# A change to a kernel

A Trainium2 kernel in raw Bass. Each change is traced through the code before it is run; then its result is given, and at the end why.

## The inputs

From the reference program:

~~~python
kernel_name = 'mk_prb_d1_jaxref_r4_0c5936'
_drawn_inputs = setup_inputs
def setup_inputs(seed: int=0):
    np.random.seed(seed)
    _w = jnp.asarray
    def _L0_attn_setup():
        import jax, jax.numpy as jnp
        import numpy as np
        HIDDEN = 512
        KEY = 512
        EPS = 1e-05
        key = jax.random.key(seed)
        k1, k2, k3 = jax.random.split(key, 3)
        B, S = (4, 512)
        x = jax.random.normal(k1, (B, S, HIDDEN), dtype=jnp.float32)
        bq = 1.0 / np.sqrt(HIDDEN)
        qkv = jax.random.uniform(k2, (HIDDEN, KEY * 3), minval=-bq, maxval=bq, dtype=jnp.float32)
        bo = 1.0 / np.sqrt(KEY)
        o_proj = jax.random.uniform(k3, (KEY, HIDDEN), minval=-bo, maxval=bo, dtype=jnp.float32)
        gamma = jnp.ones((HIDDEN,), dtype=jnp.float32)
        beta = jnp.zeros((HIDDEN,), dtype=jnp.float32)
        return {'x': x, 'qkv': qkv, 'o_proj': o_proj, 'gamma': gamma, 'beta': beta}
    _L0_attn_in = _L0_attn_setup()
    def _L0_ffn_setup():
        import jax, jax.numpy as jnp
        import numpy as np
        def _sparsify_2to4(h):
            B, S, I = h.shape
            g = h.reshape(B, S, I // 4, 4)
            a = jnp.abs(g)
            _, idx = jax.lax.top_k(a, 2)
            pos = jnp.arange(4)
            mask = (pos == idx[..., 0:1]) | (pos == idx[..., 1:2])
            return (g * mask.astype(g.dtype)).reshape(B, S, I)
        key = jax.random.key(seed)
        k1, k2, k3, k4 = jax.random.split(key, 4)
        B, S, H, I = (4, 512, 512, 2048)
        x = jax.random.normal(k1, (B, S, H), dtype=jnp.float32)
        w_gate = jax.random.normal(k2, (H, I), dtype=jnp.float32) / np.sqrt(H)
        w_up = jax.random.normal(k3, (H, I), dtype=jnp.float32) / np.sqrt(H)
        w_down = jax.random.normal(k4, (I, H), dtype=jnp.float32) / np.sqrt(I)
        return {'x': x, 'w_gate': w_gate, 'w_up': w_up, 'w_down': w_down}
    _L0_ffn_in = _L0_ffn_setup()
    _d = {'L0_attn_x': _L0_attn_in['x'], 'L0_attn_qkv': _L0_attn_in['qkv'], 'L0_attn_o_proj': _L0_attn_in['o_proj'], 'L0_attn_gamma': _L0_attn_in['gamma'], 'L0_attn_beta': _L0_attn_in['beta'], 'L0_ffn_w_gate': _L0_ffn_in['w_gate'], 'L0_ffn_w_up': _L0_ffn_in['w_up'], 'L0_ffn_w_down': _L0_ffn_in['w_down']}
    _x0 = _d['L0_attn_x']
    _d['L0_attn_x'] = jax.random.normal(jax.random.fold_in(jax.random.key(seed), 1), (1, 2048, 512), dtype=_x0.dtype)
    del _x0
    return _d
def setup_inputs(seed=0):
    import zlib
    import numpy as np
    out = dict(_drawn_inputs(seed))
    spreads = {'L0_attn_gamma': (1.0, 0.6), 'L0_attn_beta': (0.0, 0.526)}
    factors = {'L0_attn_qkv': 3.124, 'L0_attn_o_proj': 2.993}
    for name, (base, spread) in spreads.items():
        noise = np.random.default_rng([zlib.crc32(name.encode()), seed]).standard_normal(out[name].shape)
        drawn = base * np.exp(spread * noise) if base else spread * noise
        out[name] = jnp.asarray(drawn.astype(out[name].dtype))
    for name, factor in factors.items():
        out[name] = (out[name] * factor).astype(out[name].dtype)
    return out
~~~

## The kernel

This version passes the check below. Parts that the changes do not touch are left out, as marked.

~~~python
import concourse.bass as bass
from concourse import mybir
from contextlib import ExitStack
ALU = mybir.AluOpType
ACT = mybir.ActivationFunctionType
AX = mybir.AxisListType
F32 = mybir.dt.float32
F32R = mybir.dt.float32r
BF16 = mybir.dt.bfloat16
P = 128
W = 512
EPS = 1e-5
MASKED = -3.0e38
A11, A12, A22, S3, S1, S2, S4 = range(7)
B11, B21, B22, T1, T2, T3, T4 = range(7)
NOP = 7
def attention_ffn(nc, x, x_t, qkv_t, o_proj, gamma, beta, w_units, w_down, out):
    _, S, D = x.shape
    KT = D // P
    NT = S // P
    NCH = S // W
    TC = W // P
    G = 4
    NJ = w_down.shape[0] // (G * P)
    SCALE = float(D) ** -0.5
# ... lines 26 to 33 left out
    row_stats_dram = nc.dram_tensor("row_stats", (NCH, 4, TC, P), F32, kind="Internal").ap()
    xn_dram = nc.dram_tensor("xn_t", (NCH, KT, P, W), F32, kind="Internal").ap()
    resid_dram = nc.dram_tensor("resid", (NT, P, D), F32, kind="Internal").ap()
    NQ = 2 * NJ
    N_Q = 2 * NQ
    ND = N_Q
    wop_dram = nc.dram_tensor("w_operands", (NQ, P, 4 * 2 * NOP * P), F32, kind="Internal").ap()
    def fills(kind, n):
        return [(kind, n, k) for k in range(KT)]
# ... lines 43 to 51 left out
    hi, lo = ([fills(kind, m) for m in range(4)] for kind in ("split_hi", "split_lo"))
# ... lines 53 to 61 left out
    before = {3: [z_round[1][0]]}
# ... lines 63 to 83 left out
              9: xh_pre[3],
              10: xh[3][2:4],
              13: fills("w_hi", 0)[0:2],
              14: [*fills("w_hi", 0)[2:4], *fills("w_lo", 0)[2:4]]}
    for i in range(NT):
        steps += [*before.get(i, []), ("head", i, 0)]
        if i >= 1:
            steps.append(("rows_store", i - 1, 0))
        steps += between.get(i, [])
        if i + 1 < NT:
            steps.append(("scores", i + 1, 0))
            if i < 8:
                steps.append(exp[i + 1])
        steps += [*beside.get(i, []), ("attend", i, 0), *behind.get(i, []), ("rows", i, 0)]
        if i + 1 < NT:
            steps.append(("rows_load", i + 1, 0))
    def key_tiles(i):
        return [range(g, min(g + TC, i + 1)) for g in range(0, i + 1, TC)]
    HEAD = 2
    turn_no, prod_no, split_no, group_no = {}, {}, {}, {}
    def groups_of(kind, i):
        ng = len(key_tiles(i))
        return range(0, min(HEAD, ng)) if kind == "head" else range(HEAD, ng)
    for kind, n, k in steps:
        if kind == "row_turn":
            turn_no[kind, n] = len(turn_no)
        elif kind in ("head", "attend"):
            for g in groups_of(kind, n):
                turn_no["probs", n, g] = len(turn_no)
                group_no[n, g] = len(group_no)
        elif kind == "scores":
            for g in range(len(key_tiles(n))):
                prod_no[kind, n, g] = len(prod_no)
        elif kind in ("qk_weight", "vo_weight", "z", "v"):
            prod_no[kind, n, k] = len(prod_no)
            split_no[kind, n, k] = len(split_no)
    PROD_RING, TURN_RING, PT_RING = 4, 3, 2
    with ExitStack() as ctx:
        def sem(name):
            return ctx.enter_context(nc.semaphore(name))
        KB = 1024
        base = (nc.sbuf_base + 31) // 32 * 32
        def at(name, offset, shape, dt):
            return nc.alloc_sbuf_tensor_at(name, shape, dt, offset=base + offset)
        bank = [ctx.enter_context(nc.psum_tensor(f"bank{b}", [P, W], F32)) for b in range(8)]
        prod_bank, turn_bank, o_bank = bank[0:4], bank[4:7], bank[7]
        row_bank = [bank[6], bank[7], bank[0], bank[1]]
        def product_bank(no):
            return bank[no] if KT <= no < 2 * KT else prod_bank[no % PROD_RING]
        def products_ahead(no):
            return 0 if no < 2 * KT else no - 2 * KT + 1 if no < 3 * KT else no - PROD_RING + 1
        xT_hi = [at(f"xT_hi{c}", 8 * c * KB, [P, KT, W], F32R) for c in range(NCH)]
        xT_lo = [at(f"xT_lo{c}", (32 + 8 * c) * KB, [P, KT, W], F32R) for c in range(NCH)]
        xt_raw = [[at(f"xt_raw{c}_{h}", o * KB, [P, 2, W], F32) for h, o in enumerate(pair)]
                  for c, pair in enumerate(((112, 116), (16, 20), (24, 28), (120, 124)))]
        xh_raw = [at(f"xh_raw{c}", (32 + 8 * c) * KB, [P, KT, W], F32) for c in range(NCH)]
        v_hi = [at(f"v_hi{c}", (64 + 8 * c) * KB, [P, TC, D], F32R) for c in range(NCH)]
        v_lo = [at(f"v_lo{c}", (96 + 8 * c) * KB, [P, TC, D], F32R) for c in range(NCH)]
        mu_hi, mu_lo = at("mu_hi", 128 * KB, [P, KT, W], F32R), at("mu_lo", 136 * KB, [P, KT, W], F32R)
        vo_hi, vo_lo = at("vo_hi", 144 * KB, [P, KT, W], F32R), at("vo_lo", 152 * KB, [P, KT, W], F32R)
        zg_hi, zg_lo = at("zg_hi", 160 * KB, [P, KT, W], F32R), at("zg_lo", 168 * KB, [P, KT, W], F32R)
        raw = at("raw", 176 * KB, [P, 2, G * W], F32)
        rows = at("rows", 192 * KB, [P, 2, W], F32)
        pT_hi, pT_lo = at("pT_hi", 196 * KB, [P, PT_RING, W], F32R), at("pT_lo", 200 * KB, [P, PT_RING, W], F32R)
        first_raw = at("first_raw", 144 * KB, [P, 2, G * W], F32)
        xw = [at(f"xw{i}", o * KB, [P, TC, D], F32) for i, o in enumerate((80, 120))]
        rows_wide = at("rows_wide", 88 * KB, [P, 4, TC, P], F32)
        spread = [at(f"spread{c}", o * KB, [P, 4, W], F32) for c, o in enumerate((48, 24, 56, 88))]
        warm = at("warm", 160 * KB, [P, W], BF16)
        X_hi = [at(f"X_hi{o}", 8 * o * KB, [P, 2, W], F32R) for o in range(NOP)]
        X_lo = [at(f"X_lo{o}", (8 * o + 4) * KB, [P, 2, W], F32R) for o in range(NOP)]
        b12_apart, b22_apart, t1_apart = (at(name, 8 * o * KB, [P, 2, W], F32) for name, o in (("b12_apart", B11), ("b22_apart", T2), ("t1_apart", T3)))
# ... lines 156 to 176 left out
        small_end = [204 * KB]
        def small(name, cols, dt=F32):
            o = small_end[0]
            n = 1
            for c in cols:
                n *= c
            small_end[0] += (4 * n + 31) // 32 * 32
            return at(name, o, [P, *cols], dt)
# ... lines 185 to 212 left out
        prod_full, prod_hi, prod_free = sem("prod_full"), sem("prod_hi"), sem("prod_free")
# ... lines 214 to 229 left out
        PICK = 11
        X_ORDER = (B11, B21, T2, T3, T1, B22, T4)
        F_P1, F_P2, F_P6, F_P7, F_P5, F_P3, F_P4, FILLS = 1, 2, 3, 4, 5, 6, 7, 7
        block = ctx.enter_context(nc.Block())
        def w_raw(m, k):
            return (raw if m < 2 else first_raw)[:, m % 2, k * W:(k + 1) * W]
        def sums_at(q, m):
            return wsum_early[:, m, :, :] if q == 1 else wsum[q % 2][:, m, 1, :, :]
        def sum_at(q, o):
            return wsum_early[:, :, o, :] if q == 1 else wsum[q % 2][:, :, 1, o, :]
        def row_over(c, row):
            return spread[c][:, row:row + 1, :].broadcast_to((P, 2, W))
        def X_order(p):
            return X_ORDER if p == 0 else (B11, B21, T2, T1, B22, T4, T3)
        def a_tile(n, r):
            return hid_a[(2 * n + r) % 6]
        def b_tile(n, r):
            return hid_b[(2 * n + r) % 8]
        def unit_of(d, r):
            n = 2 * (d // 2) + r // 2
            return a_tile(n, r % 2) if d % 2 == 0 else b_tile(n, r % 2)
        down_half = [*range(ND - 2), ND - 1, ND - 2]
        def dw_at(j):
            return dw if j < ND // 2 - 1 else dw_last
        def dw_raw_at(j):
            return dw_raw if j < ND // 2 - 1 else dw_last_raw
        def mag_at(i):
            return mag if i < ND - 3 else mag_apart if i == ND - 3 else last_mag[i - (ND - 2)]
        def hs_hi_at(i):
            return hs_hi if i < ND - 2 else last_hi[i - (ND - 2)]
        def hs_lo_at(i):
            return hs_lo if i < ND - 2 else last_lo[i - (ND - 2)]
        def down_bank(i, t):
            return bank[((6, 7, 2, 3), (6, 7, 2, 3), (0, 1, 4, 5))[i - (ND - 3)][t] if i >= ND - 3 else 6 + (TC * i + t) % 2]
        def added_no(i, t):
            return TC * (i if i < ND - 2 else i - 1) + t + 1
        def a_free(n):
            return G * (2 * ((n - 3) // 2) + 1) if n >= 3 else 0
        def b_free(n):
            return G * (2 * ((n - 4) // 2) + 2) if n >= 4 else 0
        @block.sync
        def _(sp):
# ... lines 272 to 282 left out
            def load_xt(c):
                for h in range(2):
                    sp.dma_start(xt_raw[c][h][:], xt_chunks[c][:, 2 * h:2 * h + 2, :]).then_inc(xt_loaded[c], 16)
# ... lines 286 to 289 left out
            def load_set(q):
                for m in range(4):
                    sp.dma_start(sums_at(q, m)[:, 0:4, :], w_units[4 * q + m]).then_inc(w_raw_loaded[q % 2][m], 16)
            def flat(q):
                return wset[q % 2][:].bitcast(F32).rearrange("p m h o i -> p (m h o i)")
            def store_set(q):
                sp.wait_ge(w_op_ready, 4 * q + 4)
                sp.dma_start(wop_dram[q], flat(q)).then_inc(set_stored[q % 2], 16)
            def load_made(n):
                q = n % NQ
                sp.wait_ge(set_stored[q % 2], 16 * (NQ // 2))
                sp.dma_start(flat(n), wop_dram[q]).then_inc(set_loaded[n % 2], 16)
            def load_X(dst, loaded, k0, c):
                sp.dma_start(dst[:], xn_dram[c, k0:k0 + 2].rearrange("k p w -> p k w")).then_inc(loaded, 16)
            def load_down(j):
                for h in range(2):
                    sp.dma_start(dw_raw_at(j)[:, h, 1, :, :], down_units[j % NJ, h]).then_inc(dw_loaded[h], 16)
            for kind, n, k in steps:
# ... lines 308 to 310 left out
                elif kind == "xt_load":
                    if n == 1:
                        sp.wait_ge(prod_full, prod_no["qk_weight", 0, KT - 1] + 1)
                    elif n == 2:
                        sp.wait_ge(xn_ready[1], 2)
                    else:
                        sp.wait_ge(stats_ready, NCH)
                    load_xt(n)
                elif kind == "row_store":
# ... lines 320 to 328 left out
                elif kind == "w_load":
                    sp.wait_ge(prod_full, prod_no["z", NCH - 1, KT - 1] + 1)
                    sp.wait_ge(prod_full, prod_no["v", NCH - 1, KT - 1] + 1)
                    load_set(0)
            sp.wait_ge(prod_full, len(prod_no))
            for c in (0, 1):
                sp.wait_ge(xn_stored[c], 32)
# ... lines 336 to 342 left out
            sp.dma_start(resid_dram[NT - 1], rows[:, (NT - 1) % 2, :]).then_inc(resid_stored, 16)
            sp.wait_ge(group_attended, len(group_no))
            sp.wait_ge(resid_stored, 16 * NT)
            load_down(0)
# ... lines 347 to 401 left out
            def small_step(ins):
                nonlocal done
                done += 1
                ins.then_inc(pool_step, 1)
                pool.wait_ge(pool_step, done)
# ... lines 407 to 413 left out
                    pool.wait_ge(rstd_ready, n + 1)
                    small_step(nc.gpsimd.tensor_tensor(scaled_var[:, own], var, rstd, ALU.mult))
                    small_step(nc.gpsimd.tensor_tensor(norm_var[:, own], scaled_var[:, own], rstd, ALU.mult))
                    small_step(nc.gpsimd.tensor_scalar(norm_var_eps[:, own], norm_var[:, own], EPS, None, ALU.add))
                    nc.gpsimd.tensor_tensor(rstd2[:, own], norm_var_eps[:, own], neg_half[:], ALU.pow).then_inc(rstd2_ready, 1)
        @block.tensor
        def _(pe):
            def three(dst, pairs, **flags):
                for n, ((l_hi, l_lo), (r_hi, r_lo)) in enumerate(pairs):
                    pe.matmul(dst, l_hi, r_hi, start=(n == 0 and flags.get("first", True)), stop=False)
                    pe.matmul(dst, l_hi, r_lo, start=False, stop=False)
                    last = pe.matmul(dst, l_lo, r_hi, start=False, stop=(n == len(pairs) - 1 and flags.get("last", True)))
                return last
            def bank_of_product(no):
                pe.wait_ge(prod_free, products_ahead(no))
                return product_bank(no)
            def cols(t, k, a, b):
                return t[0][:, k, a:b], t[1][:, k, a:b]
            def product(kind, n, k, lhs, a, rhs, width=W):
                no = prod_no[kind, n, k]
                three(bank_of_product(no)[:, 0:width], [(cols(lhs, q, a, a + P), cols(rhs, q, 0, width)) for q in range(KT)]
                      ).then_inc(prod_full, 1)
            def row_bank_free(no):
                if no < TURN_RING - 1:
                    pe.wait_ge(prod_free, 2 * KT)
                elif no == TURN_RING - 1:
                    pe.wait_ge(rows_kept, 4)
            def turn_rows(n):
                no = turn_no["row_turn", n]
                if no >= TURN_RING:
                    pe.wait_ge(turn_free, no - TURN_RING + 1)
                row_bank_free(no)
                pe.wait_ge(scale_ready, n + 1)
                pe.transpose(turn_bank[no % TURN_RING][0:4 * TC, 0:P], row_stat[:, n, :, :, :].rearrange("p v t o -> p (v t o)"),
                             ident[:]).then_inc(turn_full, 1)
            def turn_probs(n, g):
                no = turn_no["probs", n, g]
                dst_bank = turn_bank[no % TURN_RING]
                if no >= TURN_RING:
                    pe.wait_ge(turn_free, no - TURN_RING + 1)
                row_bank_free(no)
                for b, t in enumerate(key_tiles(n)[g]):
                    last = pe.transpose(dst_bank[:, b * P:(b + 1) * P], raw[:, n % 2, t * P:(t + 1) * P], ident[:])
                last.then_inc(turn_full, 1)
            def attend_group(n, g):
                keys, slot = key_tiles(n)[g], group_no[n, g] % PT_RING
                pe.wait_ge(turn_free, turn_no["probs", n, g] + 1)
                three(o_bank[:], [((pT_hi[:, slot, b * P:(b + 1) * P], pT_lo[:, slot, b * P:(b + 1) * P]),
                                   (v_hi[g][:, b, :], v_lo[g][:, b, :])) for b, t in enumerate(keys)],
                      first=(g == 0), last=(g == len(key_tiles(n)) - 1)).then_inc(group_attended, 1)
            def part(of, n, m, q, lhs, left, rhs, right):
                no = prod_no[of, n, m]
                first = q == 0 and left == right == 0
                if first and products_ahead(no):
                    pe.wait_ge(prod_free, products_ahead(no))
                return pe.matmul(product_bank(no)[:], lhs[left][:, q, m * P:(m + 1) * P], rhs[right][:, q, :],
                                 start=first, stop=(q == KT - 1 and right == 1))
            def whole_parts(of, n, q, lhs, rhs):
                for m in range(KT):
                    part(of, n, m, q, lhs, 0, rhs, 0)
                    part(of, n, m, q, lhs, 1, rhs, 0)
                    part(of, n, m, q, lhs, 0, rhs, 1).then_inc(prod_full, 1)
            def weight_round(of, q, left, right):
                lhs, rhs = turned[left], turned[right]
# ... lines 478 to 485 left out
                for m in range(KT):
                    last = part(of, 0, m, q, lhs, 0, rhs, 1)
                    if q == KT - 1:
                        last.then_inc(prod_full, 1)
            def z_round(n, q):
                lhs, rhs = (mu_hi, mu_lo), (xT_hi[n], xT_lo[n])
                pe.wait_ge(prod_free, prod_no["qk_weight", 0, KT - 1] + 1)
                pe.wait_ge(xh_hi_ready, KT * n + q + 1)
                if n == q == 0:
# ... lines 495 to 510 left out
            for kind, n, k in steps:
# ... lines 512 to 514 left out
                    weight_round("vo_weight", k, 2, 3)
                elif kind == "z_round":
                    z_round(n, k)
                elif kind == "row_turn":
                    turn_rows(n)
                elif kind == "x_turn":
                    pe.wait_ge(prod_free, 2 if k == 0 else 2 * KT)
                    for i, row in ((0, 2), (1, 3)) if k == 0 else ((2, 0), (3, 1)):
                        pe.wait_ge(rows_wide_ready, i + 1)
                        for t in range(TC):
                            last = pe.transpose(row_bank[row][:, t * P:(t + 1) * P], rows_wide[:, row, t, :], ident[:])
                        last.then_inc(rows_turned, 1)
                elif kind == "v":
                    pe.wait_ge(prod_free, prod_no["vo_weight", 0, KT - 1] + 1)
                    pe.wait_ge(xh_ready, KT * (n + 1))
                    product(kind, n, k, (xT_hi[n], xT_lo[n]), k * P, (vo_hi, vo_lo))
                elif kind == "scores":
                    pe.wait_ge(prod_free, prod_no["z", n // TC, KT - 1] + 1)
                    for g, keys in enumerate(key_tiles(n)):
                        product(kind, n, g, (zg_hi, zg_lo), n % TC * P, (xT_hi[g], xT_lo[g]), len(keys) * P)
                elif kind == "head":
                    pe.wait_ge(exp_ready, n + 1)
                    for g in groups_of(kind, n):
                        turn_probs(n, g)
                elif kind == "attend":
                    if n >= 1:
                        pe.wait_ge(rows_ready, n)
                    else:
                        pe.wait_ge(rows_kept, 4)
                    pe.wait_ge(prod_free, prod_no["v", n // TC, n % TC] + 1)
                    for g in range(len(key_tiles(n))):
                        if g + HEAD < len(key_tiles(n)):
                            turn_probs(n, g + HEAD)
                        attend_group(n, g)
            pe.wait_ge(prod_free, len(prod_no))
            pe.wait_ge(turn_free, len(turn_no))
            def block_product(m, n, w_op, x_op, dst, first):
                for kt in range(2):
                    u = wset[n % 2][:, 2 * m + kt, :, w_op, :]
                    x_hi, x_lo = X_hi[x_op][:, kt, :], X_lo[x_op][:, kt, :]
                    pe.matmul(dst[:], u[:, 0, :], x_hi, start=(first and kt == 0), stop=False, skip_group_check=True)
                    pe.matmul(dst[:], u[:, 0, :], x_lo, start=False, stop=False, skip_group_check=True)
                    last = pe.matmul(dst[:], u[:, 1, :], x_hi, start=False, stop=(kt == 1), skip_group_check=True)
                last.then_inc(full[m], 1)
            def gate_up(n):
                X, Y, Z = bank[0:2], bank[2:4], bank[4:6]
                new_X = n % NQ == 0
                def X_wait(i):
                    if new_X:
                        pe.wait_ge(X_ready, NOP * (n // NQ) + X_order(n // NQ).index(X_ORDER[i]) + 1)
# ... lines 565 to 601 left out
            def bank_free(i, t):
# ... lines 603 to 606 left out
                elif i == ND - 3:
                    if t == 2:
                        pe.wait_ge(silu_ready, 4 * last + 1)
                    else:
                        pe.wait_ge(hid_ready, 4 * last + 1)
                elif i == ND - 1:
                    if t == 0:
                        pe.wait_ge(silu_ready, 4 * last + 3)
                    elif t == 1:
                        pe.wait_ge(hid_ready, 4 * last + 3)
                    else:
                        pe.wait_ge(summed[t - 2], 2 * last + 2)
            def down_part(i, t, r):
                s_hi, s_lo = hs_hi_at(i)[:, r, t * P:(t + 1) * P], hs_lo_at(i)[r][:, t * P:(t + 1) * P]
                d_h, d_l = dw_at(i // 2)[:, r // 2, 0, r % 2, :], dw_at(i // 2)[:, r // 2, 1, r % 2, :]
                dst = down_bank(i, t)[:]
                pe.matmul(dst, s_hi, d_h, start=(r == 0 and i != ND - 2), stop=False)
                pe.matmul(dst, s_hi, d_l, start=False, stop=False)
                last = pe.matmul(dst, s_lo, d_h, start=False, stop=(r == G - 1 and i != ND - 3))
                if r == G - 1:
                    last.then_inc(down_full, 1)
            def hidden_wait(i, r):
                pe.wait_ge(hs_ready, G * i + r + 1)
                if i % 2 == 0 and r % 2 == 0:
                    pe.wait_ge(dw_ready, i + r // 2 + 1)
            def down(i):
                for t in range(TC):
                    bank_free(i, t)
                    for r in range(G):
                        if t == 0:
                            hidden_wait(i, r)
                        down_part(i, t, r)
            def down_by_hidden(i, some):
                for t in some:
                    bank_free(i, t)
                for r in range(G):
                    if 0 in some:
                        hidden_wait(i, r)
                    for t in some:
                        down_part(i, t, r)
# ... lines 647 to 659 left out
        def _(act):
            def exponentials(n):
                act.wait_ge(max_ready, n + 1)
                probs = raw[:, n % 2, 0:(n + 1) * P]
                nc.scalar.activation(probs, probs, ACT.Exp, bias=neg_max[:, n % 2:n % 2 + 1], scale=SCALE,
                                     accum_out=row_sum[:, n:n + 1]).then_inc(exp_ready, 1)
            def probs_hi(n, g):
                no, gno = turn_no["probs", n, g], group_no[n, g]
                act.wait_ge(turn_full, no + 1)
                if gno >= PT_RING:
                    act.wait_ge(group_attended, gno - PT_RING + 1)
                width = len(key_tiles(n)[g]) * P
                nc.scalar.copy(pT_hi[:, gno % PT_RING, 0:width], turn_bank[no % TURN_RING][:, 0:width]).then_inc(turn_hi, 1)
            def operands_hi(q, m):
                act.wait_ge(w_summed, q + 1)
                if q == 1:
                    act.wait_ge(group_attended, len(group_no))
                nc.scalar.copy(wset[q % 2][:, m, 0, :, :], sums_at(q, m)).then_inc(w_hi, 1)
            def down_hi(j):
                for h in range(2):
                    act.wait_ge(dw_loaded[h], 16 * (j + 1))
                    nc.scalar.copy(dw_at(j)[:, h, 0, :, :], dw_raw_at(j)[:, h, 1, :, :]).then_inc(dw_hi, 1)
            def X_halves(p, some):
                for o in some:
# ... lines 684 to 688 left out
                    if p:
# ... lines 690 to 692 left out
                        elif o == T3:
                            act.wait_ge(X_ready, NOP + X_order(1).index(T1) + 1)
                    nc.scalar.copy(X_hi[o][:], (t1_apart if p and o == T1 else X_raw[o])[:]).then_inc(X_hi_ready, 1)
            exp_done = set()
            for kind, n, k in steps:
# ... lines 698 to 700 left out
                elif kind == "xh":
# ... lines 702 to 706 left out
                    if n == 3 and k == 0:
                        act.wait_ge(xn_stored[2], 32)
                    nc.scalar.activation(xT_hi[n][:, k, :], xh_raw[n][:, k, :], ACT.Identity, bias=beta_t[:, k:k + 1]).then_inc(xh_hi_ready, 1)
                elif kind == "x_turn":
                    act.wait_ge(rows_turned, 2 * k + 2)
# ... lines 712 to 746 left out
            def snapshot(m, n, fill, src, dst, wait_hid, wait_hs):
                act.wait_ge(full[m], FILLS * n + fill)
                if wait_hid:
                    act.wait_ge(hid_ready, wait_hid)
                if wait_hs:
                    act.wait_ge(hs_ready, wait_hs)
                nc.scalar.copy(dst[:], src[:]).then_inc(kept[m], 1)
            def magnitude(i, r):
                nc.scalar.activation(mag_at(i)[:, r, :], unit_of(down_half[i], r)[:], ACT.Abs).then_inc(mag_ready, 1)
            def kept_hi(i, some=range(G)):
                if i == ND - 3:
                    act.wait_ge(down_full, TC * i)
                for r in some:
                    act.wait_ge(picked, G * i + r + 1)
                    nc.scalar.copy(hs_hi_at(i)[:, r, :], unit_of(down_half[i], r)[:]).then_inc(hs_hi_ready, 1)
            def last_silu(n):
                act.wait_ge(summed[0], 2 * n + 2)
                nc.scalar.activation(g_sum[1][:], g_sum[1][:], ACT.Silu).then_inc(silu_ready, 1)
            def gate_seed(n):
                snapshot(0, n, F_P1, bank[0], bank[2], 4 * (n - 1) + 1 if n else 0, 0)
            def up_seed(n):
                snapshot(1, n, F_P1, bank[1], bank[3], 0, 0)
            def magnitudes(i, some=range(G)):
                act.wait_ge(down_full, TC * i)
                for r in some:
                    if r % 2 == 0:
                        act.wait_ge(hid_ready, 4 * (2 * (i // 2) + r // 2 + 1))
                    magnitude(i, r)
# ... lines 775 to 848 left out
        def _(dve):
            made = [0]
            def step(ins):
                made[0] += 1
                ins.then_inc(vec_step, 1)
                return made[0]
            def probs_lo(n, g):
                no = turn_no["probs", n, g]
                width, slot = len(key_tiles(n)[g]) * P, group_no[n, g] % PT_RING
                dve.wait_ge(turn_hi, group_no[n, g] + 1)
                nc.vector.tensor_tensor(pT_lo[:, slot, 0:width], turn_bank[no % TURN_RING][:, 0:width], pT_hi[:, slot, 0:width].bitcast(F32),
                                        ALU.subtract).then_inc(turn_free, 1)
            def sums(q):
                s1, s2, s3, s4, a11, a12, a22 = (sum_at(q, o) for o in (S1, S2, S3, S4, A11, A12, A22))
                for m in range(4):
                    dve.wait_ge(w_raw_loaded[q % 2][m], 16 * (q // 2 + 1))
                nc.vector.tensor_tensor(s1, s3, a22, ALU.add).then_inc(w_step, 1)
                dve.wait_ge(w_step, 3 * q + 1)
                nc.vector.tensor_tensor(s2, s1, a11, ALU.subtract).then_inc(w_step, 1)
                nc.vector.tensor_tensor(s3, a11, s3, ALU.subtract).then_inc(w_step, 1)
                dve.wait_ge(w_step, 3 * q + 3)
                nc.vector.tensor_tensor(s4, a12, s2, ALU.subtract).then_inc(w_summed, 1)
            def operands_lo(q, m):
                dve.wait_ge(w_hi, 4 * q + m + 1)
                nc.vector.tensor_tensor(wset[q % 2][:, m, 1, :, :], sums_at(q, m), wset[q % 2][:, m, 0, :, :].bitcast(F32),
                                        ALU.subtract).then_inc(w_op_ready, 1)
            def down_lo(j):
                for h in range(2):
                    dve.wait_ge(dw_hi, 2 * j + h + 1)
                    nc.vector.tensor_tensor(dw_at(j)[:, h, 1, :, :], dw_raw_at(j)[:, h, 1, :, :], dw_at(j)[:, h, 0, :, :].bitcast(F32),
                                            ALU.subtract).then_inc(dw_ready, 1)
            def X_sum(dst, a, b):
                nc.vector.tensor_tensor(dst[:], a[:], b[:], ALU.subtract).then_inc(X_summed, 1)
            def X_lo_half(p, i):
                o = X_order(p)[i]
                dve.wait_ge(X_hi_ready, NOP * p + i + 1)
                src = t1_apart if p and o == T1 else X_raw[o]
                nc.vector.tensor_tensor(X_lo[o][:], src[:], X_hi[o][:].bitcast(F32), ALU.subtract).then_inc(X_ready, 1)
            def X_first():
                dve.wait_ge(X_loaded[B11], 16)
                dve.wait_ge(b12_loaded, 16)
                X_sum(X_raw[T1], X_raw[T3], X_raw[B11])
            def X_second():
                dve.wait_ge(X_loaded[B22], 16)
                dve.wait_ge(X_summed, 1)
                X_sum(X_raw[T2], X_raw[B22], X_raw[T1])
            def X_third():
                dve.wait_ge(X_loaded[B21], 16)
                dve.wait_ge(X_summed, 2)
                X_sum(X_raw[T4], X_raw[B21], X_raw[T2])
            def X_fourth():
                X_sum(X_raw[T3], X_raw[B22], X_raw[T3])
            def second_T1():
                dve.wait_ge(X_loaded[B11], 32)
                dve.wait_ge(b12_loaded, 32)
                dve.wait_ge(full[1], FILLS * (NQ - 1) + F_P7)
                X_sum(t1_apart, b12_apart, X_raw[B11])
            def second_T2():
                dve.wait_ge(b22_loaded, 16)
                dve.wait_ge(X_summed, 4 + 1)
                X_sum(X_raw[T2], b22_apart, t1_apart)
            def second_T3():
                X_sum(X_raw[T3], b22_apart, b12_apart)
            def second_T4():
                dve.wait_ge(X_loaded[B21], 32)
                dve.wait_ge(X_summed, 4 + 2)
                dve.wait_ge(full[1], FILLS * (NQ - 1) + F_P4)
                X_sum(X_raw[T4], X_raw[B21], X_raw[T2])
            nc.vector.memset(warm[:], 0.0).then_inc(warm_ready, 1)
            for kind, n, k in steps:
# ... lines 919 to 928 left out
                elif kind == "x_stats":
                    dve.wait_ge(vec_step, stats_made)
                    for t in range(TC):
                        last = nc.vector.bn_aggr(mean_var[:, n * TC + t, :], stats[:, t, :])
                    last.then_inc(stats_ready, 1)
                elif kind == "x_scale":
                    dve.wait_ge(rstd2_ready, n + 1)
# ... lines 936 to 943 left out
                    dve.wait_ge(vec_step, done)
                    nc.vector.tensor_tensor(row_stat[:, n, 3, :, 0], shift, rstd2[:, own], ALU.mult).then_inc(scale_ready, 1)
                elif kind == "x_rows":
                    dve.wait_ge(scale_ready, 1)
                    for row in (2, 3) if k == 0 else (0, 1):
                        nc.vector.tensor_scalar(rows_wide[:, row, :, :], row_stat[:, 0, row, :, :].broadcast_to((P, TC, P)), 1.0, None,
                                                ALU.mult).then_inc(rows_wide_ready, 1)
                elif kind == "xh_pre":
                    dve.wait_ge(xt_loaded[n], 32)
# ... lines 953 to 978 left out
                    dve.wait_ge(turn_full, no + 1)
                    if n >= 2:
                        dve.wait_ge(row_stat_stored, 16 * (n - 1))
                    nc.vector.tensor_copy(rows_turned_t[0:4 * TC, :], turn_bank[no % TURN_RING][0:4 * TC, 0:P]).then_inc(turn_free, 1)
                elif kind == "xh":
                    dve.wait_ge(xh_hi_ready, KT * n + k + 1)
                    nc.vector.scalar_tensor_tensor(out=xT_lo[n][:, k, :], in0=xh_raw[n][:, k, :], scalar=beta_t[:, k:k + 1],
                                                   in1=xT_hi[n][:, k, :].bitcast(F32), op0=ALU.add, op1=ALU.subtract).then_inc(xh_ready, 1)
                elif kind in ("qk_weight", "vo_weight", "z", "v"):
                    no = prod_no[kind, n, k]
                    dst_hi, dst_lo = {"qk_weight": (mu_hi, mu_lo), "vo_weight": (vo_hi, vo_lo), "z": (zg_hi, zg_lo),
                                      "v": (v_hi[n], v_lo[n])}[kind]
                    dve.wait_ge(prod_hi, split_no[kind, n, k] + 1)
                    if kind == "v" and n >= 2 and k == 0:
                        dve.wait_ge(xn_stored[0 if n == 2 else n], 32)
                    nc.vector.tensor_tensor(dst_lo[:, k, :], product_bank(no)[:], dst_hi[:, k, :].bitcast(F32),
                                            ALU.subtract).then_inc(prod_free, 1)
                elif kind == "scores":
                    groups, slot, parts = key_tiles(n), n % 2, 0
                    if n >= 2:
                        dve.wait_ge(exp_ready, n - 1)
                    for g, keys in enumerate(groups):
                        no = prod_no[kind, n, g]
                        src = prod_bank[no % PROD_RING]
                        dve.wait_ge(prod_full, no + 1)
                        full_w = len(keys) * P - (P if g == len(groups) - 1 else 0)
                        if full_w:
                            last = nc.vector.tensor_scalar(raw[:, slot, g * W:g * W + full_w], src[:, 0:full_w], 1.0, None, ALU.mult,
                                                           ALU.max, accum_out=part_max[:, slot, parts:parts + 1])
                            parts += 1
                            if g < len(groups) - 1:
                                last.then_inc(prod_free, 1)
                    diagonal = raw[:, slot, n * P:(n + 1) * P]
                    nc.vector.tensor_tensor(diagonal, src[:, full_w:full_w + P], causal[:], ALU.add).then_inc(prod_free, 1)
                    dve.wait_ge(prod_free, prod_no[kind, n, len(groups) - 1] + 1)
                    done = step(nc.vector.reduce_max(part_max[:, slot, parts:parts + 1], diagonal, AX.X))
                    dve.wait_ge(vec_step, done)
                    done = step(nc.vector.reduce_max(row_max[:, slot:slot + 1], part_max[:, slot, 0:parts + 1], AX.X))
                    dve.wait_ge(vec_step, done)
                    nc.vector.tensor_scalar(neg_max[:, slot:slot + 1], row_max[:, slot:slot + 1], -SCALE, None,
                                            ALU.mult).then_inc(max_ready, 1)
                elif kind == "head":
                    for g in groups_of(kind, n):
                        probs_lo(n, g)
                    inverse_made = step(nc.vector.reciprocal(inv_sum[:, n:n + 1], row_sum[:, n:n + 1]))
                elif kind == "attend":
                    if n == NT - 1:
                        X_first()
                        X_second()
                    for g in groups_of(kind, n):
                        probs_lo(n, g)
                        if n == NT - 1 and g == HEAD:
                            X_third()
# ... lines 1032 to 1039 left out
                elif kind == "rows":
                    slot = n % 2
                    dve.wait_ge(rows_loaded[slot], 16 * (n // 2 + 1))
                    rows_scaled = step(nc.vector.tensor_scalar(rows[:, slot, :], rows[:, slot, :], one_rstd[:, n:n + 1],
                                                               neg_mean_rstd[:, n:n + 1], ALU.mult, ALU.add))
                    dve.wait_ge(vec_step, inverse_made)
                    dve.wait_ge(vec_step, rows_scaled)
                    dve.wait_ge(group_attended, group_no[n, len(key_tiles(n)) - 1] + 1)
                    nc.vector.scalar_tensor_tensor(out=rows[:, slot, :], in0=o_bank[:], scalar=inv_sum[:, n:n + 1],
                                                   in1=rows[:, slot, :], op0=ALU.mult, op1=ALU.add).then_inc(rows_ready, 1)
            def add_sum(m, n, src, fill, dst, snaps):
                dve.wait_ge(full[m], FILLS * n + fill)
                dve.wait_ge(kept[m], 3 * n + snaps)
                nc.vector.tensor_tensor(dst[:], src[:], dst[:], ALU.add).then_inc(summed[m], 1)
            def first_hidden(n):
                dve.wait_ge(silu_ready, 4 * n + 1)
                dve.wait_ge(full[1], FILLS * n + F_P2)
                if a_free(n):
                    dve.wait_ge(hs_ready, a_free(n))
                nc.vector.tensor_tensor(a_tile(n, 0)[:], g_sum[0][:], bank[3][:], ALU.mult).then_inc(hid_ready, 1)
            def hidden(n, result, sums, silu, up):
                dve.wait_ge(silu_ready, 4 * n + result)
                if sums:
                    dve.wait_ge(summed[1], 2 * n + sums)
                nc.vector.tensor_tensor(up[:], silu[:], up[:], ALU.mult).then_inc(hid_ready, 1)
            def add_down(i, t):
                no, d = TC * i + t, down_half[i]
                tile = (d % 2) * TC + t
                if i % NQ < 2 and t == 0:
                    dve.wait_ge(acc_loaded, 16 * (i // NQ + 1))
                dve.wait_ge(down_full, no + 1)
                nc.vector.tensor_tensor(acc[:, tile, :], down_bank(i, t)[:], acc[:, tile, :], ALU.add).then_inc(added, 1)
            def first_beats(i):
                dve.wait_ge(mag_ready, G * (i + 1))
                m = mag_at(i)
                nc.vector.tensor_tensor(beats_a[:], m[:, 0:G:2, :], m[:, 1:G:2, :], ALU.is_ge).then_inc(pick_step, 1)
                nc.vector.tensor_tensor(beats_b[:], m[:, 0:2, :], m[:, 2:4, :], ALU.is_ge).then_inc(pick_step, 1)
            def last_beats(i):
                m = mag_at(i)
                nc.vector.tensor_tensor(beats_c[:, 0, :], m[:, 0, :], m[:, 3, :], ALU.is_ge).then_inc(pick_step, 1)
                nc.vector.tensor_tensor(beats_c[:, 1, :], m[:, 1, :], m[:, 2, :], ALU.is_ge).then_inc(pick_step, 1)
# ... lines 1081 to 1093 left out
            def keep(i, r):
                wins, bound, rule = ((pair_sum[:, 0, :], 2.0, ALU.is_ge), (pair_sum[:, 1, :], 1.0, ALU.is_ge),
                                     (beats_b[:, 0, :], 0.0, ALU.is_ge), (beats_b[:, 1, :], 1.0, ALU.is_le))[r]
                h = unit_of(down_half[i], r)
                nc.vector.scalar_tensor_tensor(out=h[:], in0=wins, scalar=bound, in1=h[:], op0=rule, op1=ALU.mult).then_inc(picked, 1)
            def kept_lo(i, r):
                dve.wait_ge(hs_hi_ready, G * i + r + 1)
                nc.vector.tensor_tensor(hs_lo_at(i)[r][:], unit_of(down_half[i], r)[:], hs_hi_at(i)[:, r, :].bitcast(F32),
                                        ALU.subtract).then_inc(hs_ready, 1)
            def last_block(n):
                add_sum(0, n, bank[4], F_P4, g_sum[1], 3)
                add_sum(1, n, bank[5], F_P4, a_tile(n, 1), 3)
                hidden(n, 4, 2, g_sum[1], a_tile(n, 1))
            for n in range(N_Q):
# ... lines 1108 to 1154 left out
                if n == 1:
                    dve.wait_ge(resid_stored, 16 * NT)
                nc.vector.tensor_tensor(b_tile(n, 0)[:], g_sum[3][:], bank[1][:], ALU.mult).then_inc(hid_ready, 1)
                if n < N_Q - 1:
                    last_block(n)
# ... lines 1160 to 1208 left out
            def keep_all(i):
                keep(i, 0)
                for r in range(1, G):
                    keep(i, r)
                    kept_lo(i, r - 1)
                kept_lo(i, G - 1)
# ... lines 1215 to 1230 left out
INPUTS = ["L0_attn_x", "x_t", "L0_attn_qkv", "L0_attn_o_proj", "L0_attn_gamma", "L0_attn_beta",
          "w_units", "L0_ffn_w_down"]
def kernel(**inputs):
# ... lines 1234 to 1238 left out
    def unit_blocks(w):
        blocks = w.reshape(2, 2, P, 4, P, 2, 2).transpose(3, 5, 1, 2, 6, 0, 4)
        return np.stack([blocks[:, :, :, :, 0, 0], blocks[:, :, :, :, 0, 1], blocks[:, :, :, :, 1, 1], blocks[:, :, :, :, 1, 0]], axis=4)
# ... lines 1242 to 1254 left out
    for name in INPUTS:
        a = np.ascontiguousarray(laid[name])
        arrays[name] = a
        args.append(nc.dram_tensor(name, a.shape, mybir.dt.from_np(a.dtype), kind="ExternalInput").ap())
    result = nc.dram_tensor("result", x.shape, F32, kind="ExternalOutput").ap()
# ... lines 1260 to 1263 left out
~~~

## The check

Each version is built for the chip and then run in the instruction-level simulator with its race detector on. The run must end, and the outputs must be finite and agree with the reference within bounds. A version can fail by a data race, a semaphore race, a deadlock, NaN or inf, wrong values, a read of memory that it has not written, or a refusal by the build. The simulator fills memory that was never written with NaN and refuses most reads of bytes that still belong to an earlier tile. The race detector takes semaphore waits and drains, with what follows from them, as order. Queue order serves between TensorE's matmuls and transposes, except in the row-tile case below; on another engine it does not order a compute instruction's write after an earlier compute instruction's read, whatever the distance. It also counts as data races, when nothing orders them, two engines on one PSUM bank and 32-partition quadrant, reads included; two matmuls from different row tiles of one tiling mode into one bank and quadrant; and two Pool instructions in which different Q7 cores both read or both write the same 16 partitions, the cores being counted from each operand's start partition. A wait on an engine's compute instruction covers its earlier compute instructions. Most reads of SBUF or PSUM bytes last written under another tensor's name are refused, padding included.

## Change 1, to the kernel above

~~~diff
--- before.py
+++ after.py
@@ -99,6 +99,11 @@
             steps.append(("rows_load", i + 1, 0))
     def key_tiles(i):
         return [range(g, min(g + TC, i + 1)) for g in range(0, i + 1, TC)]
+    def score_spans(i):
+        spans = [(keys[0], len(keys)) for keys in key_tiles(i)]
+        if len(spans) > 1 and spans[-1][1] == 1:
+            spans[-2:] = [(spans[-2][0], TC - 1), (spans[-2][0] + TC - 1, 2)]
+        return spans
     HEAD = 2
     turn_no, prod_no, split_no, group_no = {}, {}, {}, {}
     def groups_of(kind, i):
@@ -112,7 +117,7 @@
                 turn_no["probs", n, g] = len(turn_no)
                 group_no[n, g] = len(group_no)
         elif kind == "scores":
-            for g in range(len(key_tiles(n))):
+            for g in range(len(score_spans(n))):
                 prod_no[kind, n, g] = len(prod_no)
         elif kind in ("qk_weight", "vo_weight", "z", "v"):
             prod_no[kind, n, k] = len(prod_no)
@@ -134,6 +139,7 @@
             return 0 if no < 2 * KT else no - 2 * KT + 1 if no < 3 * KT else no - PROD_RING + 1
         xT_hi = [at(f"xT_hi{c}", 8 * c * KB, [P, KT, W], F32R) for c in range(NCH)]
         xT_lo = [at(f"xT_lo{c}", (32 + 8 * c) * KB, [P, KT, W], F32R) for c in range(NCH)]
+        xT_wide = [at(name, o * KB, [P, (NCH + 1) * KT * W], F32R) for name, o in (("xT_wide_hi", 0), ("xT_wide_lo", 32))]
         xt_raw = [[at(f"xt_raw{c}_{h}", o * KB, [P, 2, W], F32) for h, o in enumerate(pair)]
                   for c, pair in enumerate(((112, 116), (16, 20), (24, 28), (120, 124)))]
         xh_raw = [at(f"xh_raw{c}", (32 + 8 * c) * KB, [P, KT, W], F32) for c in range(NCH)]
@@ -429,10 +435,24 @@
                 return product_bank(no)
             def cols(t, k, a, b):
                 return t[0][:, k, a:b], t[1][:, k, a:b]
-            def product(kind, n, k, lhs, a, rhs, width=W):
+            def product(kind, n, k, lhs, a, rhs):
                 no = prod_no[kind, n, k]
-                three(bank_of_product(no)[:, 0:width], [(cols(lhs, q, a, a + P), cols(rhs, q, 0, width)) for q in range(KT)]
-                      ).then_inc(prod_full, 1)
+                three(bank_of_product(no)[:], [(cols(lhs, q, a, a + P), cols(rhs, q, 0, W)) for q in range(KT)]).then_inc(prod_full, 1)
+            def keys_of(t, count, q):
+                c, b = divmod(t, TC)
+                if b + count <= TC:
+                    return xT_hi[c][:, q, b * P:(b + count) * P], xT_lo[c][:, q, b * P:(b + count) * P]
+                assert (b, count) == (TC - 1, 2)
+                a, far = (c * KT + q) * W + b * P, KT * W - b * P
+                hi, lo = (wide[:, a:a + 2 * far].rearrange("p (b w) -> p b w", w=far)[:, :, 0:P] for wide in xT_wide)
+                return hi, lo
+            def score_product(n, g):
+                t, count = score_spans(n)[g]
+                no, a = prod_no["scores", n, g], n % TC * P
+                dst = bank_of_product(no)[:, 0:count * P]
+                if t // TC != (t + count - 1) // TC:
+                    dst = dst.rearrange("p (b w) -> p b w", w=P)
+                three(dst, [(cols((zg_hi, zg_lo), q, a, a + P), keys_of(t, count, q)) for q in range(KT)]).then_inc(prod_full, 1)
             def row_bank_free(no):
                 if no < TURN_RING - 1:
                     pe.wait_ge(prod_free, 2 * KT)
@@ -530,8 +550,8 @@
                     product(kind, n, k, (xT_hi[n], xT_lo[n]), k * P, (vo_hi, vo_lo))
                 elif kind == "scores":
                     pe.wait_ge(prod_free, prod_no["z", n // TC, KT - 1] + 1)
-                    for g, keys in enumerate(key_tiles(n)):
-                        product(kind, n, g, (zg_hi, zg_lo), n % TC * P, (xT_hi[g], xT_lo[g]), len(keys) * P)
+                    for g in range(len(score_spans(n))):
+                        score_product(n, g)
                 elif kind == "head":
                     pe.wait_ge(exp_ready, n + 1)
                     for g in groups_of(kind, n):
@@ -994,23 +1014,23 @@
                     nc.vector.tensor_tensor(dst_lo[:, k, :], product_bank(no)[:], dst_hi[:, k, :].bitcast(F32),
                                             ALU.subtract).then_inc(prod_free, 1)
                 elif kind == "scores":
-                    groups, slot, parts = key_tiles(n), n % 2, 0
+                    spans, slot, parts = score_spans(n), n % 2, 0
                     if n >= 2:
                         dve.wait_ge(exp_ready, n - 1)
-                    for g, keys in enumerate(groups):
+                    for g, (first, count) in enumerate(spans):
                         no = prod_no[kind, n, g]
                         src = prod_bank[no % PROD_RING]
                         dve.wait_ge(prod_full, no + 1)
-                        full_w = len(keys) * P - (P if g == len(groups) - 1 else 0)
+                        full_w = count * P - (P if g == len(spans) - 1 else 0)
                         if full_w:
-                            last = nc.vector.tensor_scalar(raw[:, slot, g * W:g * W + full_w], src[:, 0:full_w], 1.0, None, ALU.mult,
+                            last = nc.vector.tensor_scalar(raw[:, slot, first * P:first * P + full_w], src[:, 0:full_w], 1.0, None, ALU.mult,
                                                            ALU.max, accum_out=part_max[:, slot, parts:parts + 1])
                             parts += 1
-                            if g < len(groups) - 1:
+                            if g < len(spans) - 1:
                                 last.then_inc(prod_free, 1)
                     diagonal = raw[:, slot, n * P:(n + 1) * P]
                     nc.vector.tensor_tensor(diagonal, src[:, full_w:full_w + P], causal[:], ALU.add).then_inc(prod_free, 1)
-                    dve.wait_ge(prod_free, prod_no[kind, n, len(groups) - 1] + 1)
+                    dve.wait_ge(prod_free, prod_no[kind, n, len(spans) - 1] + 1)
                     done = step(nc.vector.reduce_max(part_max[:, slot, parts:parts + 1], diagonal, AX.X))
                     dve.wait_ge(vec_step, done)
                     done = step(nc.vector.reduce_max(row_max[:, slot:slot + 1], part_max[:, slot, 0:parts + 1], AX.X))
~~~

### Trace

1. The hunks, in order.
- `score_spans(i)`: turns `key_tiles(i)` into (first tile, count); when the last span has one tile, the last two become (start, 3) and (start+3, 2).
- `prod_no["scores", n, g]` is counted over `score_spans(n)`.
- New tensors `xT_wide_hi` at 0 KB and `xT_wide_lo` at 32 KB, F32R, `[P, (NCH + 1) * KT * W]`.
- `product` loses `width`; new `keys_of` and `score_product` read `xT_hi`/`xT_lo` or `xT_wide`, write `bank_of_product(no)`, increment `prod_full`.
- The TensorE "scores" step calls `score_product`.
- The VectorE "scores" step loops over spans: `full_w`, the offset into `raw`, the `part_max` column, `prod_free`.

2. Constants. S = 2048 and D = 512 give KT = 4, NT = 16, NCH = 4, TC = 4. Spans by row tile:
- n = 0: (0,1); a single span, unchanged.
- n = 3: (0,4).
- n = 4: (0,4),(4,1) becomes (0,3),(3,2).
- n = 8: (0,4),(4,3),(7,2).
- n = 12: (0,4),(4,4),(8,3),(11,2).
- n = 15: four spans of 4.

Only n = 4, 8, 12 change, and each still covers tiles 0..n once.

3. Do the semaphore counts move? The replacement puts two spans where two stood, so `len(score_spans(n)) == len(key_tiles(n))`, and `prod_no` holds the same numbers. `score_product` ends in one `.then_inc(prod_full, 1)` per span. VectorE increments `prod_free` once per span: by `last.then_inc(prod_free, 1)` for g < last, by the `diagonal` add for the last. The bank wait `pe.wait_ge(prod_free, products_ahead(no))` is still issued through `bank_of_product(no)`. For scores, no is past the first 2·KT products, so `product_bank(no)` is `prod_bank[no % PROD_RING]`, the bank that VectorE takes as `src`. `turn_no` and `group_no` still follow `key_tiles`. No wait value differs from before.

4. `product` without `width`. The printed caller is the "v" step, which used the default W; `[:]` on a `[P, W]` bank equals `[:, 0:W]`. A caller in the left-out lines 495 to 510 cannot be checked.

5. Sizes of the new tensors. 5 × 4 × 512 = 10240 elements × 4 B = 40 KB per partition. `xT_wide_hi` spans 0 to 40 KB, over `xT_hi0..3` (0 to 32 KB) and `xT_lo0`. `xT_wide_lo` spans 32 to 72 KB, over `xT_lo0..3` and `v_hi0` (64 to 72 KB). They are placed by `at` at fixed offsets inside ranges already used, well below `small_end` at 204 KB, so no space is added.

6. The index arithmetic in `keys_of` for the straddling span. n = 4, g = 1: t = 3, count = 2, c = 0, b = 3; b + count = 5 > 4, and the assert (3, 2) holds. `a = (c * KT + q) * W + b * P` = 512q + 384; `far = KT * W - b * P` = 2048 − 384 = 1664.
- Block 0 starts at 512q + 384, the address of `xT_hi[0][:, q, 384:512]`, key tile 3.
- Block 1 starts at a + 1664 = 2048 + 512q, the address of `xT_hi[1][:, q, 0:128]`, key tile 4.

Largest case, n = 12: t = 11, c = 2, q = 3: a = 11 × 512 + 384 = 6016; the slice ends at 6016 + 3328 = 9344 ≤ 10240. Block 1 starts at 7680 = 3 × 2048 + 3 × 512, which is `xT_hi[3][:, 3, 0:128]`. The addresses are the intended ones and stay in bounds.

7. Is the operand legal for TensorE? The moving operand is `[128, 2, 128]` with steps 1664 and 1 along the free side. The Trainium skill, "SBUF — State Buffer", states that partitions come from dim 0 alone, that later dims are element steps inside the partition, and that the step must fit 16 bits. 1664 fits, and the pattern stays inside the 10240-element row. The output `dst.rearrange("p (b w) -> p b w", w=P)` is 256 contiguous fp32 columns, 1 KiB of one 2 KiB bank, with `start` set on the first of the twelve matmuls by `three`. The printed lines give no ground for a refusal by the build.

8. Is the read ordered after its writers by address? Tile 3 lies in chunk 0 and tile 4 in chunk 1, both read by "scores" 4 before the change (g = 0 and g = 1). The step begins with `pe.wait_ge(prod_free, prod_no["z", n // TC, KT - 1] + 1)`, so it follows the z product of chunk n // 4, whose `z_round` waits on `xh_hi_ready`; the wait for the lo half is in left-out lines. The union of bytes read in the step is unchanged and the last `prod_full` value covers all of it, which closes the question of a race with later writers such as `X_hi`.

9. Who writes those bytes under the name `xT_wide_hi` or `xT_wide_lo`? The names occur in the allocation and in `for wide in xT_wide` inside `keys_of`, a read. The last writers of the bytes before the straddling reads are
- `nc.scalar.activation(xT_hi[n][:, k, :], xh_raw[n][:, k, :], ACT.Identity, ...)`, under the name `xT_hi{n}`;
- `nc.vector.scalar_tensor_tensor(out=xT_lo[n][:, k, :], ...)`, under the name `xT_lo{n}`.

The diff adds no write to `xT_wide`, and the name is new, so the left-out lines cannot hold one. The kernel's other aliases are written under their own name before being read: `xh_raw` shares 32 to 64 KB with `xT_lo`, and the "xh" step reads `xh_raw`, then writes `xT_lo`, which TensorE reads as `xT_lo`. The new read breaks that pattern. At n = 4, g = 1, q = 0, `pe.matmul(dst, l_hi, r_hi, ...)` reads `xT_wide_hi` elements 384..511 and 2048..2175, last written as `xT_hi0` and `xT_hi1`. The check refuses most reads of bytes last written under another tensor's name. That matmul is such a read on every schedule.

10. The VectorE side. n = 4: g = 0 has `full_w` = 384 into `raw[:, 0, 0:384]`; g = 1 has `full_w` = 256 − 128 = 128 into `raw[:, 0, 384:512]`; the diagonal takes `src[:, 128:256]` into `raw[:, 0, 512:640]`. All 640 columns are written before `exponentials(4)` reads them. `parts` grows by one at these rows: at n = 12, four spans have `full_w` > 0, so the diagonal's maximum goes to column 4, where it went to column 3 before. n = 13 to 15 already use column 4, so the left-out allocation of `part_max` has at least five columns.

11. Weighing. Counts, banks, bounds and offsets hold (steps 3, 5, 6, 10), and the values would be right if the aliased read were let through. One fault remains and it is certain: the first straddling score product, at row tile 4, reads bytes under `xT_wide_hi` that belong to `xT_hi0` and `xT_hi1`. Row tiles 0 to 3 take the `b + count <= TC` branch and run as before, so nothing fails earlier in the run. A build refusal of the three-dimensional F32R operand would come sooner but has no support in the printed lines. The version is expected to build and then stop in the simulator on a refused read of another tensor's data.

Verdict before the run: it reads memory that it has not written, or goes out of bounds (chance of passing: 10 in 100).

### Result

The version read memory that it had not written, or went out of bounds.

~~~text
RuntimeError: Attempt to read data for sbuf tensor xT_wide_hi_57 (id: 14) accessed memory that's potentially conflicting with
  - xT_hi0_49 (line 132, 
~~~

## Trying a fix

Step 9 found this fault: `xT_wide_hi_57` is the tensor read, and `xT_hi0_49`, from line 132 where the message is cut, owns the bytes. The repair must give writers and straddling reads one name, so the chunks become views of `xT_wide`, which cures `xT_wide_lo` too.

~~~diff
--- before.py
+++ after.py
@@ -138,7 +138,7 @@
         def products_ahead(no):
             return 0 if no < 2 * KT else no - 2 * KT + 1 if no < 3 * KT else no - PROD_RING + 1
-        xT_hi = [at(f"xT_hi{c}", 8 * c * KB, [P, KT, W], F32R) for c in range(NCH)]
-        xT_lo = [at(f"xT_lo{c}", (32 + 8 * c) * KB, [P, KT, W], F32R) for c in range(NCH)]
         xT_wide = [at(name, o * KB, [P, (NCH + 1) * KT * W], F32R) for name, o in (("xT_wide_hi", 0), ("xT_wide_lo", 32))]
+        xT_hi, xT_lo = ([wide[:, c * KT * W:(c + 1) * KT * W].rearrange("p (k w) -> p k w", w=W) for c in range(NCH)]
+                        for wide in xT_wide)
         xt_raw = [[at(f"xt_raw{c}_{h}", o * KB, [P, 2, W], F32) for h, o in enumerate(pair)]
                   for c, pair in enumerate(((112, 116), (16, 20), (24, 28), (120, 124)))]
~~~

Every chunk write and read now carries the wide tensor's name at the same byte addresses, so the straddling read finds its own data; counts and waits stay. The spare 8 KB of each wide tensor serves only the slice bounds and is never accessed. Partial overlap with `xt_raw` and `xh_raw` should be harmless, because the "xh" step already mixes names within one range by bytes. A left-out line that needs a tensor handle instead of a view is the main risk. Chance of passing: 85 in 100.

The patched version passed the check.

The run confirms that one tensor name for the writers and the straddling read satisfies the check. Addresses, instructions and waits are the same as in the failing version, so the patch only quiets the check; the patched version was not run on a chip. It gives up no part of the change and no overlap. The spare 8 KB of each `xT_wide` tensor, kept for the slice end at 9344, is named but never accessed.

## Why change 1 failed

The deciding rule is the check's: most reads of bytes last written under another tensor's name are refused, this matmul's among them. Before the change, score products read these bytes as `xT_hi` and `xT_lo`, the names they were written under. Only the checker objects: the code shows the right bytes at those addresses, and the Trainium skill, "SBUF — State Buffer", states that later dims step within the partition (not run on a chip).

The trace in hindsight. Step 9 decided it: it found no write under the wide names and named the owner of the bytes. The result settles the doubt of steps 7 and 11: the build accepted the three-dimensional F32R operand, and the patched version keeps it. Three steps rested on left-out lines: step 4 (other callers of `product`), step 8 (the wait for the lo half) and step 10 (the width of `part_max`, inferred from n = 13 to 15). The patched version leaves those places unchanged and passed the check. The trace named no second fault, and the run showed none.

To carry over. When a change allocates a new tensor over addresses of existing ones in order to read across them in one operand, find, for every byte read under the new name, the last write before that read; if it went under another name, the check refuses most such reads, a matmul's as here among them, even where the addresses and the order are right. Views of one tensor for both writers and reader meet the rule, and the slice ends must then be recounted against that tensor's row.
